# A change to a kernel

A Trainium2 kernel in Tile for eight cores. Each change is traced through the code before it is run; then its result is given, and at the end why.

## The inputs

From the reference program:

~~~python
kernel_name = 'mk_perceiver_d1_seqx_r4_88d1f6'
~~~

The reference program's inputs, by name, type and shape, before any split over the cores:

~~~text
x: bfloat16 [64, 64, 256]
ctx_1024: bfloat16 [64, 256, 256]
L0_xattn_Wq: bfloat16 [256, 1024]
L0_xattn_Wkv: bfloat16 [256, 2048]
L0_xattn_Wo: bfloat16 [1024, 256]
L0_xattn_bo: bfloat16 [256]
L0_attn_Wq: bfloat16 [256, 256]
L0_attn_Wk: bfloat16 [256, 256]
L0_attn_Wv: bfloat16 [256, 256]
L0_attn_ln_gamma: bfloat16 [256]
L0_attn_ln_beta: bfloat16 [256]
L0_ffn_w1: bfloat16 [1024, 256]
L0_ffn_conv_w: bfloat16 [1024, 1, 3]
L0_ffn_conv_b: bfloat16 [1024]
L0_ffn_w2: bfloat16 [256, 1024]
~~~

## The kernel

This version passes the check below.

~~~python
from concourse import bass, mybir
F32 = mybir.dt.float32
BF = mybir.dt.bfloat16
I32 = mybir.dt.int32
ALU = mybir.AluOpType
ACTF = mybir.ActivationFunctionType
AX = mybir.AxisListType
MAGIC = 12582912.0
def input_shard_spec():
    s = ("core_a", "core_b", "hbm")
    return {"x": (s, None, None), "ctx_1024": (s, None, None)}
class Kern:
    def __init__(self, tc, ins, outs):
        self.tc, self.nc, self.ins, self.outs = tc, tc.nc, ins, outs
    def load_weights(self):
        nc, ins, w = self.nc, self.ins, self.wp
        t = {}
        xs, cxs = [], []
        xv = ins["x"][:, :, :].rearrange("b t d -> (b t) d")
        cv = ins["ctx_1024"][:, :, :].rearrange("b (c p) d -> p (b c) d", p=128)
        def pair(i):
            x = w.tile([128, 256], BF, name="x%d" % i)
            nc.sync.dma_start(x[:], xv[i * 128:(i + 1) * 128, :])
            cx = w.tile([128, 4, 256], BF, name="cx%d" % i)
            nc.sync.dma_start(cx[:], cv[:, i * 4:(i + 1) * 4, :])
            xs.append(x)
            cxs.append(cx)
        def mat(nm, src, pat, shape, **kw):
            t[nm] = w.tile(shape, BF, name=nm)
            nc.sync.dma_start(t[nm][:], src.rearrange(pat, p=128))
        pair(0)
        mat("wq", ins["L0_xattn_Wq"][:, :], "(c p) n -> p c n", [128, 2, 1024])
        wkv = ins["L0_xattn_Wkv"][:, :]
        mat("wk", wkv[:, 0:1024], "(c p) n -> p c n", [128, 2, 1024])
        mat("wv", wkv[:, 1024:2048], "(c p) n -> p c n", [128, 2, 1024])
        pair(1)
        mat("wo", ins["L0_xattn_Wo"][:, :], "(j p) n -> p j n", [128, 8, 256])
        for k in ("Wq", "Wk", "Wv"):
            mat("a" + k, ins["L0_attn_" + k][:, :], "(c p) n -> p c n", [128, 2, 256])
        mat("w1", ins["L0_ffn_w1"][:, :], "(j p) n -> p j n", [128, 8, 256])
        for nm, key in (("bo", "L0_xattn_bo"), ("gam", "L0_attn_ln_gamma"), ("bet", "L0_attn_ln_beta")):
            t[nm] = w.tile([128, 256], BF, name=nm)
            nc.sync.dma_start(t[nm][:], ins[key][:].rearrange("(o n) -> o n", o=1).broadcast_to((128, 256)))
        t["cw"] = w.tile([128, 1024, 3], BF, name="cw")
        nc.sync.dma_start(t["cw"][:].rearrange("p c k -> p (c k)"),
                          ins["L0_ffn_conv_w"][:, 0, :].rearrange("(o c) k -> o (c k)", o=1).broadcast_to((128, 3072)))
        self.cbz = w.tile([128, 1024], BF, name="cbz")
        nc.gpsimd.memset(self.cbz[:], 0.0)
        nc.sync.dma_start(self.cbz[0:1, :], ins["L0_ffn_conv_b"][:].rearrange("(o n) -> o n", o=1))
        mat("w2", ins["L0_ffn_w2"][:, :], "(c p) n -> p c n", [128, 2, 1024])
        pair(2)
        pair(3)
        self.t, self.xs, self.cxs = t, xs, cxs
    def consts(self):
        nc, w = self.nc, self.wp
        self.idf = w.tile([128, 128], F32, name="idf")
        nc.gpsimd.memset(self.idf[:], 1.0)
        nc.gpsimd.affine_select(out=self.idf[:], in_=self.idf[:], pattern=[[-1, 128]], base=0,
                                channel_multiplier=1, compare_op=ALU.is_equal, fill=0.0)
        self.idb = w.tile([128, 128], BF, name="idb")
        nc.vector.tensor_copy(self.idb[:], self.idf[:])
        self.ones = w.tile([128, 128], F32, name="ones")
        nc.vector.memset(self.ones[:], 1.0)
        self.halfb = w.tile([128, 128], BF, name="halfb")
        nc.vector.memset(self.halfb[:], 0.5)
        self.mhalf = w.tile([128, 1], F32, name="mhalf")
        nc.vector.memset(self.mhalf[:], -0.5)
        io = w.tile([128, 64], I32, name="io")
        d0 = w.tile([128, 64], F32, name="d0")
        d1 = w.tile([128, 64], F32, name="d1")
        self.dist = w.tile([128, 64], F32, name="dist")
        for b in range(2):
            sl = slice(64 * b, 64 * b + 64)
            nc.gpsimd.iota(io[sl, :], pattern=[[1, 64]], base=0, channel_multiplier=-1)
        nc.vector.tensor_copy(d0[:], io[:])
        nc.vector.tensor_scalar(out=d1[:], in0=d0[:], scalar1=-1.0, scalar2=None, op0=ALU.mult)
        nc.vector.tensor_tensor(out=d0[:], in0=d0[:], in1=d1[:], op=ALU.max)
        nc.vector.tensor_scalar(out=self.dist[:], in0=d0[:], scalar1=1.0 / 1024.0, scalar2=None, op0=ALU.mult)
    def tern_scale(self, src, name):
        nc, w = self.nc, self.wp
        s = w.tile([128, 1], F32, name=name + "_s")
        junk = self.bg.tile([128, 2048], BF, name="junk", tag="PT")
        nc.scalar.activation(out=junk[:], in_=src, func=ACTF.Abs, accum_out=s[:])
        ps = self.bank("n")
        nc.tensor.matmul(ps[:, 0:1], self.ones[:], s[:], start=True, stop=True)
        m = w.tile([128, 1], F32, name=name + "_m")
        nc.vector.tensor_scalar(out=m[:], in0=ps[:, 0:1], scalar1=1.0 / 262144.0, scalar2=1e-5, op0=ALU.mult, op1=ALU.max)
        hp = w.tile([128, 1], F32, name=name + "_hp")
        hn = w.tile([128, 1], F32, name=name + "_hn")
        nc.vector.tensor_scalar(out=hp[:], in0=m[:], scalar1=0.5, scalar2=None, op0=ALU.mult)
        nc.vector.tensor_scalar(out=hn[:], in0=m[:], scalar1=-0.5, scalar2=None, op0=ALU.mult)
        return m, hp, hn
    def ternary(self, src, hp, hn, name, shape):
        nc = self.nc
        a = self.bg.tile(shape, BF, name=name + "_a", tag="th", bufs=3)
        nc.vector.tensor_scalar(out=a[:], in0=src[:], scalar1=hn[:], scalar2=None, op0=ALU.is_lt)
        o = self.bg.tile(shape, BF, name=name + "_t", tag="th", bufs=3)
        nc.vector.tensor_scalar(out=o[:], in0=src[:], scalar1=hp[:], scalar2=None, op0=ALU.is_gt)
        nc.vector.tensor_tensor(out=o[:], in0=o[:], in1=a[:], op=ALU.subtract)
        return o
    def tr(self, out, in_):
        self.nc.tensor.transpose(out, in_, self.idb[:])
    def prep_x(self):
        nc, w, t = self.nc, self.wp, self.t
        self.wkT = w.tile([128, 8, 256], BF, name="wkT")
        for half in range(2):
            ps = self.bank("n", BF)
            for jj in range(4):
                for c in range(2):
                    j = half * 4 + jj
                    self.tr(ps[:, jj * 256 + c * 128: jj * 256 + c * 128 + 128], t["wk"][:, c, j * 128:(j + 1) * 128])
            nc.vector.tensor_copy(self.wkT[:, half * 4:half * 4 + 4, :], ps[:].rearrange("p (j n) -> p j n", j=4))
    def prep_rest(self):
        nc, w, t = self.nc, self.wp, self.t
        self.aT = {}
        for k in ("Wq", "Wk", "Wv"):
            o = w.tile([128, 2, 256], BF, name="T" + k)
            ps = self.bank("a", BF)
            for ic in range(2):
                for oc in range(2):
                    self.tr(ps[:, ic * 256 + oc * 128: ic * 256 + oc * 128 + 128], t["a" + k][:, oc, ic * 128:(ic + 1) * 128])
            nc.vector.tensor_copy(o[:], ps[:, 0:512].rearrange("p (j n) -> p j n", j=2))
            self.aT[k] = o
        yield
        self.m1, hp, hn = self.tern_scale(t["w1"][:].rearrange("p j n -> p (j n)"), "w1s")
        T1 = self.ternary(t["w1"], hp, hn, "w1q", [128, 8, 256])
        yield
        cwc = self.bg.tile([128, 3, 1024], BF, name="cwc", tag="PT")
        nc.scalar.activation(out=cwc[:], in_=t["cw"][:].rearrange("p c k -> p k c"), func=ACTF.Copy, scale=0.5)
        self.w1T = w.tile([128, 3, 2, 1024], BF, name="w1T")
        t1T = self.bg.tile([128, 2, 1024], BF, name="t1T", tag="th", bufs=3)
        for c in range(2):
            ps = self.bank("n", BF)
            for j in range(8):
                self.tr(ps[:, j * 128:(j + 1) * 128], T1[:, j, c * 128:(c + 1) * 128])
            nc.vector.tensor_copy(t1T[:, c], ps[:])
        for k in range(3):
            for c in range(2):
                nc.vector.tensor_tensor(out=self.w1T[:, k, c], in0=t1T[:, c], in1=cwc[:, k], op=ALU.mult)
        yield
        self.m2, hp, hn = self.tern_scale(t["w2"][:].rearrange("p j n -> p (j n)"), "w2s")
        T2 = self.ternary(t["w2"], hp, hn, "w2q", [128, 2, 1024])
        yield
        self.w2T = w.tile([128, 8, 256], BF, name="w2T")
        for half in range(2):
            ps = self.bank("n", BF)
            for jj in range(4):
                for c in range(2):
                    j = half * 4 + jj
                    self.tr(ps[:, jj * 256 + c * 128: jj * 256 + c * 128 + 128], T2[:, c, j * 128:(j + 1) * 128])
            nc.vector.tensor_copy(self.w2T[:, half * 4:half * 4 + 4, :], ps[:].rearrange("p (j n) -> p j n", j=4))
        yield
    def rstd(self, var, tag):
        nc, s = self.nc, self.sm
        rs = s.tile([128, 1], F32, name=tag + "rs")
        ve = s.tile([128, 1], F32, name=tag + "ve")
        nc.vector.tensor_scalar(out=ve[:], in0=var, scalar1=1e-5, scalar2=None, op0=ALU.add)
        nc.gpsimd.tensor_tensor(out=rs[:], in0=ve[:], in1=self.mhalf[:], op=ALU.pow)
        return rs
    def stats(self, src, tag):
        nc, s = self.nc, self.sm
        st = s.tile([128, 6], F32, name=tag + "st")
        nc.vector.bn_stats(out=st[:], in_=src)
        ag = s.tile([128, 2], F32, name=tag + "ag")
        nc.vector.bn_aggr(out=ag[:], in_=st[:])
        return ag
    def ln(self, src, out, tag):
        nc, s = self.nc, self.sm
        st = s.tile([128, 6], F32, name=tag + "st")
        nc.vector.bn_stats(out=st[:], in_=src)
        ag = s.tile([128, 2], F32, name=tag + "ag")
        nc.vector.bn_aggr(out=ag[:], in_=st[:])
        rs = self.rstd(ag[:, 1:2], tag)
        nc.vector.tensor_scalar(out=out, in0=src, scalar1=ag[:, 0:1], scalar2=rs[:], op0=ALU.subtract, op1=ALU.mult)
    def bank(self, tag, dt=F32):
        return self.ps.tile([128, 512] if dt == F32 else [128, 1024], dt, name="ps" + tag, tag=tag, bufs=self.banks[tag])
    def front(self, i, d):
        nc, s, b, t = self.nc, self.sm, self.bg, self.t
        x, cx = self.xs[i], self.cxs[i]
        xn = b.tile([128, 256], BF, name="xn")
        self.ln(x[:], xn[:], "l1")
        cxT = d["cxT"] = b.tile([128, 2, 512], BF, name="cxT")
        pc = self.bank("f", BF)
        for c in range(2):
            for k in range(4):
                self.tr(pc[:, c * 512 + k * 128: c * 512 + (k + 1) * 128], cx[:, k, c * 128:(c + 1) * 128])
        nc.vector.tensor_copy(cxT[:], pc[:].rearrange("p (c n) -> p c n", c=2))
        yield
        xnT = self.trans2(xn, "xnT", "f")
        yield
        qT = b.tile([128, 8, 128], BF, name="qT")
        for hh in range(2):
            ps = self.bank("f")
            for j in range(hh * 4, hh * 4 + 4):
                for c in range(2):
                    nc.tensor.matmul(ps[:, (j % 4) * 128:(j % 4 + 1) * 128], t["wq"][:, c, j * 128:(j + 1) * 128], xnT[:, c, :], start=(c == 0), stop=(c == 1))
            nc.scalar.copy(qT[:, hh * 4:hh * 4 + 4], ps[:].rearrange("p (j n) -> p j n", j=4))
            yield
        qp = d["qp"] = b.tile([128, 2, 2, 8, 2, 64], BF, name="qp")
        for hh in range(2):
            for c in range(2):
                pp = [self.bank("f") for _ in range(2)]
                for j in range(4):
                    for par in range(2):
                        jj = hh * 4 + j
                        nc.tensor.matmul(pp[par][:, j * 128:(j + 1) * 128], self.wkT[par * 64:par * 64 + 64, jj, c * 128:(c + 1) * 128],
                                         qT[par * 64:par * 64 + 64, jj, :], start=True, stop=True)
                for par in range(2):
                    nc.scalar.copy(qp[:, c, hh, par * 4:par * 4 + 4].rearrange("p a b q -> p (a b q)"), pp[par][:])
                yield
        V = d["V"] = b.tile([128, 4, 16, 65], BF, name="V")
        nc.gpsimd.memset(V[:, :, :, 64:65], 1.0)
        for k in range(4):
            for n in range(2):
                ps = self.bank("f")
                for c in range(2):
                    nc.tensor.matmul(ps[:], cxT[:, c, k * 128:(k + 1) * 128], t["wv"][:, c, n * 512:(n + 1) * 512], start=(c == 0), stop=(c == 1))
                nc.scalar.copy(V[:, k, n * 8:n * 8 + 8, 0:64], ps[:].rearrange("p (h d) -> p h d", h=8))
                yield
    def back(self, i, d):
        nc, s, b, t = self.nc, self.sm, self.bg, self.t
        cxT, qp, V, x = d["cxT"], d["qp"], d["V"], self.xs[i]
        xb = b.tile([128, 256], F32, name="xb")
        nc.gpsimd.tensor_tensor(out=xb[:], in0=x[:], in1=t["bo"][:], op=ALU.add)
        PT = b.tile([128, 4, 2, 8, 64], BF, name="PT")
        o = b.tile([128, 16, 64], BF, name="o")
        for hh in range(2):
            for k in range(4):
                ps = self.bank("b")
                for c in range(2):
                    nc.tensor.matmul(ps[:], cxT[:, c, k * 128:(k + 1) * 128], qp[:, c, hh, :, k // 2, :], start=(c == 0), stop=(c == 1))
                nc.scalar.activation(out=PT[:, k, hh].rearrange("p a q -> p (a q)"), in_=ps[:], func=ACTF.Exp, scale=0.125)
                yield
            for g in range(2):
                po = self.bank("b")
                for hl in range(4):
                    h = hh * 8 + g * 4 + hl
                    for bb in range(2):
                        for kc in range(2):
                            nc.tensor.matmul(po[bb * 64:bb * 64 + 64, hl * 65:hl * 65 + 65], PT[:, bb * 2 + kc, hh, (h % 2) * 4 + (h % 8) // 2, :],
                                             V[:, bb * 2 + kc, h, :], start=(kc == 0), stop=(kc == 1))
                pv = po[:, 0:260].rearrange("p (h e) -> p h e", h=4)
                h0 = hh * 8 + g * 4
                r = self.sums[:, i, h0:h0 + 4]
                nc.vector.reciprocal(out=r, in_=pv[:, :, 64])
                nc.vector.tensor_tensor(out=o[:, h0:h0 + 4, :], in0=pv[:, :, 0:64],
                                        in1=r.rearrange("p (h o) -> p h o", o=1).broadcast_to((128, 4, 64)), op=ALU.mult)
                yield
        oT = b.tile([128, 8, 128], BF, name="oT")
        pp = self.bank("b", BF)
        of = o[:].rearrange("p h d -> p (h d)")
        for j in range(8):
            self.tr(pp[:, j * 128:(j + 1) * 128], of[:, j * 128:(j + 1) * 128])
        nc.vector.tensor_copy(oT[:].rearrange("p j n -> p (j n)"), pp[:])
        yield
        pw = self.bank("b")
        for j in range(8):
            nc.tensor.matmul(pw[:, 0:256], oT[:, j], t["wo"][:, j], start=(j == 0), stop=(j == 7))
        x1 = b.tile([128, 256], F32, name="x1")
        nc.vector.tensor_tensor(out=x1[:], in0=pw[:, 0:256], in1=xb[:], op=ALU.add)
        d["x1"] = x1
        yield
    def trans2(self, src, name, tag):
        nc = self.nc
        o = self.bg.tile([128, 2, 128], BF, name=name)
        pp = self.bank(tag, BF)
        for c in range(2):
            self.tr(pp[:, c * 128:(c + 1) * 128], src[:, c * 128:(c + 1) * 128])
        nc.vector.tensor_copy(o[:], pp[:, 0:256].rearrange("p (c n) -> p c n", c=2))
        return o
    def attn(self, i, x1, out):
        nc, s, b, t = self.nc, self.sm, self.bg, self.t
        y = b.tile([128, 256], BF, name="y")
        self.ln(x1[:], y[:], "l2")
        xb = b.tile([128, 256], F32, name="x1b", tag="xb")
        nc.gpsimd.tensor_tensor(out=xb[:], in0=x1[:], in1=t["bet"][:], op=ALU.add)
        yield
        yT = self.trans2(y, "yT", "a")
        yield
        pq = self.bank("a")[:].rearrange("p (a n) -> p a n", a=4)
        for w, k in enumerate(("Wq", "Wk")):
            for ec in range(2):
                for c in range(2):
                    nc.tensor.matmul(pq[:, w * 2 + ec], self.aT[k][:, c, ec * 128:(ec + 1) * 128], yT[:, c], start=(c == 0), stop=(c == 1))
        k2 = b.tile([128, 2, 128], BF, name="k2")
        nc.scalar.copy(k2[:], pq[:, 2:4])
        q2 = b.tile([128, 2, 2, 2, 64], BF, name="q2")
        for par in range(2):
            nc.vector.tensor_scalar(out=q2[:, :, :, par, :], in0=pq[:, 0:2].rearrange("p c (b k) -> p c b k", b=2),
                                    scalar1=self.pmask[:, par:par + 1], scalar2=None, op0=ALU.mult)
        pv = self.bank("a")
        for c in range(2):
            nc.tensor.matmul(pv[:, 0:256], yT[:, c], self.aT["Wv"][:, c, :], start=(c == 0), stop=(c == 1))
        v2 = b.tile([128, 16, 17], BF, name="v2")
        nc.gpsimd.memset(v2[:, :, 16:17], 1.0)
        nc.scalar.copy(v2[:, :, 0:16], pv[:, 0:256].rearrange("p (h d) -> p h d", h=16))
        yield
        S = b.tile([128, 4, 4, 64], F32, name="S", tag="th", bufs=3)
        for i4 in range(4):
            pb = self.bank("a")
            for ec in range(2):
                for bb in range(2):
                    nc.tensor.matmul(pb[bb * 64:bb * 64 + 64, ec * 128:(ec + 1) * 128], k2[i4 * 32:i4 * 32 + 32, ec, bb * 64:bb * 64 + 64],
                                     q2[i4 * 32:i4 * 32 + 32, ec, bb].rearrange("p r k -> p (r k)"), start=True, stop=True,
                                     tile_position=(i4 * 32, bb * 64))
            nc.vector.tensor_tensor(out=S[:, i4], in0=pb[:, 0:256].rearrange("p (e k) -> p e k", e=4),
                                    in1=self.dist[:].rearrange("p (o k) -> p o k", o=1).broadcast_to((128, 4, 64)), op=ALU.mult)
        yield
        P = b.tile([128, 4, 4, 64], BF, name="P2")
        nc.scalar.activation(out=P[:].rearrange("p a b q -> p (a b q)"), in_=S[:].rearrange("p a b q -> p (a b q)"), func=ACTF.Exp)
        yield
        po = self.bank("a")
        for h in range(16):
            ec, i4, par = h // 8, (h % 8) // 2, h % 2
            for bb in range(2):
                bs = slice(bb * 64, bb * 64 + 64)
                nc.tensor.matmul(po[bs, h * 17:(h + 1) * 17], P[bs, i4, ec * 2 + par, :], v2[bs, h, :], start=True, stop=True,
                                 tile_position=(bb * 64, bb * 64))
        pov = po[:, 0:272].rearrange("p (h e) -> p h e", h=16)
        r = self.sums[:, i, 16:32]
        nc.vector.reciprocal(out=r, in_=pov[:, :, 16])
        ao = b.tile([128, 16, 16], F32, name="ao")
        nc.vector.tensor_tensor(out=ao[:], in0=pov[:, :, 0:16], in1=r.rearrange("p (h o) -> p h o", o=1).broadcast_to((128, 16, 16)), op=ALU.mult)
        yield
        af = ao[:].rearrange("p h d -> p (h d)")
        ag = self.stats(af, "l3")
        rs = self.rstd(ag[:, 1:2], "l3")
        nc.vector.scalar_tensor_tensor(out=af, in0=af, scalar=ag[:, 0:1], in1=t["gam"][:], op0=ALU.subtract, op1=ALU.mult)
        x2 = b.tile([128, 256], F32, name="x2")
        nc.vector.scalar_tensor_tensor(out=x2[:], in0=af, scalar=rs[:], in1=xb[:], op0=ALU.mult, op1=ALU.add)
        out.append(x2)
        yield
    def ffn(self, x2, res):
        nc, s, b, t = self.nc, self.sm, self.bg, self.t
        ag = self.stats(x2[:], "l4")
        rs = self.rstd(ag[:, 1:2], "l4")
        z = b.tile([128, 256], F32, name="z")
        nc.vector.tensor_scalar(out=z[:], in0=x2[:], scalar1=ag[:, 0:1], scalar2=None, op0=ALU.subtract)
        am = s.tile([128, 1], F32, name="am")
        nc.vector.tensor_reduce(out=am[:], in_=z[:], axis=AX.X, op=ALU.max, apply_absolute_value=True)
        nc.vector.tensor_scalar(out=am[:], in0=am[:], scalar1=rs[:], scalar2=1e-5, op0=ALU.mult, op1=ALU.max)
        sc = s.tile([128, 1], F32, name="sc")
        nc.vector.reciprocal(out=sc[:], in_=am[:])
        nc.vector.tensor_scalar(out=sc[:], in0=sc[:], scalar1=rs[:], scalar2=127.0, op0=ALU.mult, op1=ALU.mult)
        dq = s.tile([128, 1], F32, name="dq")
        nc.vector.tensor_scalar(out=dq[:], in0=am[:], scalar1=self.m1[:], scalar2=1.0 / 127.0, op0=ALU.mult, op1=ALU.mult)
        nc.vector.tensor_scalar(out=z[:], in0=z[:], scalar1=sc[:], scalar2=MAGIC, op0=ALU.mult, op1=ALU.add)
        zq = b.tile([128, 256], BF, name="zq")
        nc.vector.tensor_scalar(out=zq[:], in0=z[:], scalar1=MAGIC, scalar2=dq[:], op0=ALU.subtract, op1=ALU.mult)
        zT = b.tile([128, 3, 2, 2, 64], BF, name="zT")
        nc.gpsimd.memset(zT[:], 0.0)
        yield
        pp = self.bank("n", BF)
        for c in range(2):
            self.tr(pp[:, c * 128:(c + 1) * 128], zq[:, c * 128:(c + 1) * 128])
        pv = pp[:, 0:256].rearrange("p (c b n) -> p c b n", c=2, b=2)
        nc.vector.tensor_copy(zT[:, 1], pv)
        nc.scalar.copy(zT[:, 0, :, :, 1:64], pv[:, :, :, 0:63])
        nc.vector.tensor_copy(zT[:, 2, :, :, 0:63], pv[:, :, :, 1:64])
        yield
        h = b.tile([128, 1024], F32, name="h", tag="th", bufs=3)
        for n in range(2):
            ns = slice(n * 512, n * 512 + 512)
            ph = self.bank("n")
            nc.tensor.matmul(ph[:], self.halfb[:], self.cbz[:, ns], start=True, stop=False)
            for k in (1, 0, 2):
                for c in range(2):
                    nc.tensor.matmul(ph[:], zT[:, k, c].rearrange("p b n -> p (b n)"), self.w1T[:, k, c, ns], start=False, stop=(k == 2 and c == 1))
            nc.scalar.activation(out=h[:, ns], in_=ph[:], func=ACTF.Tanh)
            nc.vector.scalar_tensor_tensor(out=h[:, ns], in0=h[:, ns], scalar=1.0, in1=ph[:], op0=ALU.add, op1=ALU.mult)
            yield
        am = s.tile([128, 1], F32, name="am2")
        nc.vector.tensor_reduce(out=am[:], in_=h[:], axis=AX.X, op=ALU.max, apply_absolute_value=True)
        nc.vector.tensor_scalar(out=am[:], in0=am[:], scalar1=1e-5, scalar2=1.0 / 127.0, op0=ALU.max, op1=ALU.mult)
        sc = s.tile([128, 1], F32, name="sc2")
        nc.vector.reciprocal(out=sc[:], in_=am[:])
        dq = s.tile([128, 1], F32, name="dq2")
        nc.vector.tensor_tensor(out=dq[:], in0=am[:], in1=self.m2[:], op=ALU.mult)
        hq = b.tile([128, 1024], BF, name="hq")
        hT = b.tile([128, 8, 128], BF, name="hT")
        pp = self.bank("n", BF)[:].rearrange("p (j n) -> p j n", j=8)
        for n in range(2):
            ns = slice(n * 512, n * 512 + 512)
            nc.vector.tensor_scalar(out=h[:, ns], in0=h[:, ns], scalar1=sc[:], scalar2=MAGIC, op0=ALU.mult, op1=ALU.add)
            nc.vector.tensor_scalar(out=hq[:, ns], in0=h[:, ns], scalar1=MAGIC, scalar2=None, op0=ALU.subtract)
            for j in range(4 * n, 4 * n + 4):
                self.tr(pp[:, j], hq[:, j * 128:(j + 1) * 128])
        yield
        nc.vector.tensor_copy(hT[:], pp)
        pf = self.bank("n")
        for j in range(8):
            nc.tensor.matmul(pf[:, 0:256], hT[:, j], self.w2T[:, j], start=(j == 0), stop=(j == 7))
        nc.vector.scalar_tensor_tensor(out=res, in0=pf[:, 0:256], scalar=dq[:], in1=x2[:], op0=ALU.mult, op1=ALU.add)
    def run(self):
        tc, nc = self.tc, self.nc
        with tc.sbuf_pool(name="w", bufs=1) as self.wp, tc.sbuf_pool(name="sm", bufs=3) as self.sm, \
                tc.sbuf_pool(name="bg", bufs=2) as self.bg, tc.psum_pool(name="ps", bufs=1) as self.ps:
            self.banks = {"f": 2, "b": 2, "a": 2, "n": 2}
            self.load_weights()
            self.consts()
            self.pmask = self.wp.tile([128, 2], F32, name="pmask")
            for par in range(2):
                nc.vector.tensor_reduce(out=self.pmask[:, par:par + 1],
                                        in_=self.idf[:].rearrange("p (a r d) -> p a r d", a=4, r=2)[:, :, par, :],
                                        axis=AX.XY, op=ALU.add)
            self.sums = self.wp.tile([128, 4, 32], F32, name="sums")
            mine = [self.wp.tile([128, 256], BF, name="mine%d" % i) for i in range(4)]
            every = [self.wp.tile([128, 8, 256], BF, name="every%d" % i) for i in range(4)]
            ov = self.outs[0][:, :, :].rearrange("(r i b) t d -> i (b t) r d", r=8, i=4)
            with tc.collective(replica_groups=[list(range(8))], shared_outs=[e[:] for e in every], sems=4) as cc:
                ds = [{} for _ in range(4)]
                def chain(i):
                    o = []
                    yield from self.attn(i, ds[i]["x1"], o)
                    yield from self.ffn(o[0], mine[i][:])
                    cc.remote_dma_broadcast_einops(every[i][:], mine[i][:], remote_sem=cc.sems[i], repeat="R p f -> S p R f")
                    cc.wait_inc(cc.sems[i], 16, acquire=[every[i][:]])
                    nc.sync.dma_start(out=ov[i], in_=every[i][:])
                def weave(*gs):
                    gs = list(gs)
                    while gs:
                        for g in list(gs):
                            if next(g, gs) is gs:
                                gs.remove(g)
                self.prep_x()
                weave(self.front(0, ds[0]))
                weave(self.back(0, ds[0]), self.front(1, ds[1]), self.prep_rest())
                weave(chain(0), self.back(1, ds[1]), self.front(2, ds[2]))
                weave(chain(1), self.back(2, ds[2]), self.front(3, ds[3]))
                weave(chain(2), self.back(3, ds[3]))
                weave(chain(3))
def kernel(tc, ins, outs):
    Kern(tc, ins, outs).run()
~~~

## The check

Each version is built for the chip and then run in the instruction-level simulator with its race detector on. The run must end, and the outputs must be finite and agree with the reference within bounds. A version can fail by a data race, a semaphore race, a deadlock, NaN or inf, wrong values, a read of memory that it has not written, or a refusal by the build. The simulator fills memory that was never written with NaN and refuses most reads of bytes that still belong to an earlier tile. Tile gives a tile its slot at its first write; tiles of one tag take their slots in the order in which the code first writes them, while other ready work may be reordered; a deadlock over slots is found when the kernel is built.

## Change 1, to the kernel above

~~~diff
--- before.py
+++ after.py
@@ -78,11 +78,13 @@
         nc.vector.tensor_scalar(out=self.dist[:], in0=d0[:], scalar1=1.0 / 1024.0, scalar2=None, op0=ALU.mult)
     def tern_scale(self, src, name):
         nc, w = self.nc, self.wp
-        s = w.tile([128, 1], F32, name=name + "_s")
-        junk = self.bg.tile([128, 2048], BF, name="junk", tag="PT")
-        nc.scalar.activation(out=junk[:], in_=src, func=ACTF.Abs, accum_out=s[:])
+        s = w.tile([128, 4], F32, name=name + "_s")
+        for q in range(4):
+            junk = self.bg.tile([128, 512], BF, name="junk")
+            nc.scalar.activation(out=junk[:], in_=src[:, q * 512:(q + 1) * 512], func=ACTF.Abs, accum_out=s[:, q:q + 1])
         ps = self.bank("n")
-        nc.tensor.matmul(ps[:, 0:1], self.ones[:], s[:], start=True, stop=True)
+        for q in range(4):
+            nc.tensor.matmul(ps[:, 0:1], self.ones[:], s[:, q:q + 1], start=(q == 0), stop=(q == 3))
         m = w.tile([128, 1], F32, name=name + "_m")
         nc.vector.tensor_scalar(out=m[:], in0=ps[:, 0:1], scalar1=1.0 / 262144.0, scalar2=1e-5, op0=ALU.mult, op1=ALU.max)
         hp = w.tile([128, 1], F32, name=name + "_hp")
@@ -126,7 +128,10 @@
         T1 = self.ternary(t["w1"], hp, hn, "w1q", [128, 8, 256])
         yield
         cwc = self.bg.tile([128, 3, 1024], BF, name="cwc", tag="PT")
-        nc.scalar.activation(out=cwc[:], in_=t["cw"][:].rearrange("p c k -> p k c"), func=ACTF.Copy, scale=0.5)
+        for k in range(3):
+            for c in range(2):
+                cs = slice(c * 512, c * 512 + 512)
+                nc.gpsimd.tensor_scalar(out=cwc[:, k, cs], in0=t["cw"][:, cs, k], scalar1=0.5, scalar2=None, op0=ALU.mult)
         self.w1T = w.tile([128, 3, 2, 1024], BF, name="w1T")
         t1T = self.bg.tile([128, 2, 1024], BF, name="t1T", tag="th", bufs=3)
         for c in range(2):
@@ -177,10 +182,18 @@
     def front(self, i, d):
         nc, s, b, t = self.nc, self.sm, self.bg, self.t
         x, cx = self.xs[i], self.cxs[i]
+        tags = ["f", "f", "n", "f", "f", "a"] if i == 0 else ["f"]
+        nb = [0]
+        def bank(dt=F32):
+            nb[0] += 1
+            return self.bank(tags[nb[0] % len(tags)], dt)
+        def evac(dst, src):
+            self.evn += 1
+            (nc.vector.tensor_copy if self.evn % (2, 4, 8, 8)[i] == 0 else nc.scalar.copy)(dst, src)
         xn = b.tile([128, 256], BF, name="xn")
         self.ln(x[:], xn[:], "l1")
         cxT = d["cxT"] = b.tile([128, 2, 512], BF, name="cxT")
-        pc = self.bank("f", BF)
+        pc = bank(BF)
         for c in range(2):
             for k in range(4):
                 self.tr(pc[:, c * 512 + k * 128: c * 512 + (k + 1) * 128], cx[:, k, c * 128:(c + 1) * 128])
@@ -190,32 +203,32 @@
         yield
         qT = b.tile([128, 8, 128], BF, name="qT")
         for hh in range(2):
-            ps = self.bank("f")
+            ps = bank()
             for j in range(hh * 4, hh * 4 + 4):
                 for c in range(2):
                     nc.tensor.matmul(ps[:, (j % 4) * 128:(j % 4 + 1) * 128], t["wq"][:, c, j * 128:(j + 1) * 128], xnT[:, c, :], start=(c == 0), stop=(c == 1))
-            nc.scalar.copy(qT[:, hh * 4:hh * 4 + 4], ps[:].rearrange("p (j n) -> p j n", j=4))
+            evac(qT[:, hh * 4:hh * 4 + 4], ps[:].rearrange("p (j n) -> p j n", j=4))
             yield
         qp = d["qp"] = b.tile([128, 2, 2, 8, 2, 64], BF, name="qp")
         for hh in range(2):
             for c in range(2):
-                pp = [self.bank("f") for _ in range(2)]
+                pp = [bank() for _ in range(2)]
                 for j in range(4):
                     for par in range(2):
                         jj = hh * 4 + j
                         nc.tensor.matmul(pp[par][:, j * 128:(j + 1) * 128], self.wkT[par * 64:par * 64 + 64, jj, c * 128:(c + 1) * 128],
                                          qT[par * 64:par * 64 + 64, jj, :], start=True, stop=True)
                 for par in range(2):
-                    nc.scalar.copy(qp[:, c, hh, par * 4:par * 4 + 4].rearrange("p a b q -> p (a b q)"), pp[par][:])
+                    evac(qp[:, c, hh, par * 4:par * 4 + 4].rearrange("p a b q -> p (a b q)"), pp[par][:])
                 yield
         V = d["V"] = b.tile([128, 4, 16, 65], BF, name="V")
         nc.gpsimd.memset(V[:, :, :, 64:65], 1.0)
         for k in range(4):
             for n in range(2):
-                ps = self.bank("f")
+                ps = bank()
                 for c in range(2):
                     nc.tensor.matmul(ps[:], cxT[:, c, k * 128:(k + 1) * 128], t["wv"][:, c, n * 512:(n + 1) * 512], start=(c == 0), stop=(c == 1))
-                nc.scalar.copy(V[:, k, n * 8:n * 8 + 8, 0:64], ps[:].rearrange("p (h d) -> p h d", h=8))
+                evac(V[:, k, n * 8:n * 8 + 8, 0:64], ps[:].rearrange("p (h d) -> p h d", h=8))
                 yield
     def back(self, i, d):
         nc, s, b, t = self.nc, self.sm, self.bg, self.t
@@ -409,25 +422,43 @@
             ov = self.outs[0][:, :, :].rearrange("(r i b) t d -> i (b t) r d", r=8, i=4)
             with tc.collective(replica_groups=[list(range(8))], shared_outs=[e[:] for e in every], sems=4) as cc:
                 ds = [{} for _ in range(4)]
-                def chain(i):
-                    o = []
-                    yield from self.attn(i, ds[i]["x1"], o)
-                    yield from self.ffn(o[0], mine[i][:])
-                    cc.remote_dma_broadcast_einops(every[i][:], mine[i][:], remote_sem=cc.sems[i], repeat="R p f -> S p R f")
-                    cc.wait_inc(cc.sems[i], 16, acquire=[every[i][:]])
-                    nc.sync.dma_start(out=ov[i], in_=every[i][:])
-                def weave(*gs):
-                    gs = list(gs)
-                    while gs:
-                        for g in list(gs):
-                            if next(g, gs) is gs:
-                                gs.remove(g)
+                self.evn = 0
+                def fronts():
+                    for i in range(4):
+                        yield from self.front(i, ds[i])
+                        ds[i]["front"] = True
+                def backs():
+                    for i in range(4):
+                        while "qp" not in ds[i] or "V" not in ds[i]:
+                            yield
+                        yield from self.back(i, ds[i])
+                def attns():
+                    for i in range(4):
+                        while "x1" not in ds[i] or not self.ready:
+                            yield
+                        o = []
+                        yield from self.attn(i, ds[i]["x1"], o)
+                        ds[i]["x2"] = o[0]
+                def ffns():
+                    for i in range(4):
+                        while "x2" not in ds[i]:
+                            yield
+                        yield from self.ffn(ds[i]["x2"], mine[i][:])
+                        cc.remote_dma_broadcast_einops(every[i][:], mine[i][:], remote_sem=cc.sems[i], repeat="R p f -> S p R f")
+                        cc.wait_inc(cc.sems[i], 16, acquire=[every[i][:]])
+                        nc.sync.dma_start(out=ov[i], in_=every[i][:])
+                def prep():
+                    yield from self.prep_rest()
+                    self.ready = True
+                self.ready = False
                 self.prep_x()
-                weave(self.front(0, ds[0]))
-                weave(self.back(0, ds[0]), self.front(1, ds[1]), self.prep_rest())
-                weave(chain(0), self.back(1, ds[1]), self.front(2, ds[2]))
-                weave(chain(1), self.back(2, ds[2]), self.front(3, ds[3]))
-                weave(chain(2), self.back(3, ds[3]))
-                weave(chain(3))
+                F, B, A, N, P = fronts(), backs(), attns(), ffns(), prep()
+                for _ in range(8):
+                    next(F)
+                live = [N, A, B, F, P]
+                while live:
+                    for g in list(live):
+                        if next(g, live) is live:
+                            live.remove(g)
 def kernel(tc, ins, outs):
     Kern(tc, ins, outs).run()
~~~

### Trace

1. The diff, hunk by hunk.
- `tern_scale`: `s` grows to [128,4]; `junk` becomes a [128,512] BF tile with its own tag in `bg` (2 slots); one Abs activation becomes four; one matmul becomes a group of four into `ps[:, 0:1]`.
- `prep_rest`: one scalar-engine copy of `cw` into `cwc` becomes six `nc.gpsimd.tensor_scalar` calls.
- `front`: banks rotate over `f`, `n`, `a` for i=0; `evac` picks the vector or scalar engine by `self.evn`.
- `run`: `chain` and `weave` are replaced by five generators N, A, B, F, P, run round-robin after eight `next(F)`, with gates on `ds` keys and `self.ready`.

2. `tern_scale`. The source is viewed as [128,2048]; q=0 covers 0:512, q=1 512:1024, q=3 1536:2048, so all columns are covered. Each activation fills one column of `s`, and the four matmuls accumulate all four: start at q=0, stop at q=3. Does any other group open in that bank meanwhile? The four are written consecutively into one tile of tag `n`, and the Trainium skill states that matmuls complete in program order, so the sum is the same total. Closed.

3. Space. `junk` adds 2 x 1024 B, and the total is close to the limit, so it is added up.
- Pool `w`: wq, wk, wv, wo 16384; aW* 3072; w1 4096; bo/gam/bet 1536; cw 6144; cbz 2048; w2 4096; x and cx 10240; idf, idb, ones, halfb, io, d0, d1, dist 2560; wkT 4096; T* 3072; w1T 12288; w2T 4096; mine 2048; every 16384. Sum 92160. `sums` 512 and ten small tiles at 32 B add 832.
- Pool `bg`, per slot: xn 512, cxT 2048, xnT 512, qT 2048, qp 8192, V 8320, xb 1024, PT 8192, o 2048, oT 2048, x1 1024, y 512, yT 512, k2 512, q2 1024, v2 544, P2 2048, ao 1024, x2 1024, z 1024, zq 512, zT 1536, hq 2048, hT 2048, junk 1024 = 51360. Doubled 102720; `th` adds 3 x 4096 = 12288.
- Pool `sm`: 22 tags x 3 x 32 = 2112.
- Total 210112 B against about 208 KiB (about 212,800 B). It fits by about 2,700 B.

4. `cwc`. For k=2, c=1: `cwc[:, 2, 512:1024]` reads `t["cw"][:, 512:1024, 2]`, 512 elements each side. Both operands are in SBUF, so the rule that GpSimd cannot reach PSUM is not touched. The six calls cover [3,1024]. The reader, the `w1T` product on the vector engine, follows in program order. Closed.

5. `evac` and the banks. `self.evn = 0` is set before any `next(F)`; the generators are lazy. Sources are PSUM and destinations SBUF, on the vector or scalar engine, both allowed to read PSUM. Tags for i=0 start at index 1: f, n, f, f, a, f, ... and all have two banks. `pp` takes two tiles; with the tags two deep, both fit together, even where both are `f`. The total stays at eight banks.

6. The gates. `attns` waits on `x1` and `self.ready`; `x1` is put in `d` after its write is issued. `ready` follows the whole of `prep_rest`, so `aT`, `w1T`, `m1`, `m2`, `w2T` exist before `attn` and `ffn`. `x2` is published after `attn` ends. These close.

7. The remaining gate: `while "qp" not in ds[i] or "V" not in ds[i]: yield`. When are those keys set? `front` has `V = d["V"] = b.tile([128, 4, 16, 65], BF, name="V")` before the loop that fills V. So the key appears when the tile is named, with only part of it written. `ds[i]["front"] = True` is set after `front` ends, but no printed line reads it. Does F stay ahead of B anyway?

8. Count of `front(0)` yields: 1 after cxT, 2 after xnT, 3 and 4 for qT, 5 to 8 for qp, then 9 to 16 for V in the order (k,n) = 00, 01, 10, 11, 20, 21, 30, 31. `for _ in range(8): next(F)` stops at yield 8: qp is complete, V not yet named.

9. Rounds, in the order N, A, B, F, P:
- Round 1: B finds no "V" and yields. F does step 9: names V, memsets column 64, writes k=0, n=0.
- Round 2: B starts `back(0)`: xb, score k=0, exp. F writes (0,1).
- Round 3: B score k=1. F writes (1,0).
- Round 4: B score k=2. F writes (1,1).
- Round 5: B score k=3. F writes (2,0).
- Round 6: B runs g=0, before F moves to (2,1).

10. What does g=0 read? `V[:, bb * 2 + kc, h, :]` with h = 0..3, bb = 0,1, kc = 0,1, so k = 0..3. Heads 0..3 belong to n=0, columns 0:64 plus the ones column. Written by then for n=0: k = 0, 1, 2. `V[:, 3, 0:8, 0:64]` is written by step 15, which F reaches in round 7. At bb=1, kc=1 the matmul therefore reads `V[:, 3, 0, 0:64]` with no write in front of it; only element 64 is set.

11. Can scheduling repair it? Dependencies follow the order in which the code issues accesses. The matmul on k=3 comes first, so the later evacuation into that range is ordered after the read, as a write after a read. No reordering puts it before. V(0) is the first tile of its tag, so the slot holds no old values that could pass as data: the bytes are the simulator's fill for unwritten memory.

12. The other new orders, briefly. Round 7: g=1 reads heads 4..7 at k=3 n=0, again before F's step 15 in that round. For later i the same gate leaves the same kind of lag. PT and `cwc` share a tag with two slots: PT(0) in round 2, `cwc` in round 3, and `cwc` is released by the w1T products of the same step, before PT(1) is needed. `th` is shared by P's tiles, then S and h, whose generators are gated by `ready`. No cycle over slots shows.

13. Weighing. Space, engines, accumulation and slots close. The one fault is the gate on the key "V", which opens when the tile is named and not when it is filled: `back(0)` reads `V[:, 3, 0:4, 0:64]` one round before its write is issued, on every schedule. The likely first report is a read of never-written memory; should the read itself go unreported, NaN would pass through `po` into `o`. The forecast is failure by an unwritten read.

Verdict before the run: it reads memory that it has not written, or goes out of bounds (chance of passing: 3 in 100).

### Result

The version read memory that it had not written, or went out of bounds.

~~~text
concourse.bass_interp.WorkerFailure: Worker process crashed during simulation: 1 (exit code 1), 2 (exit code 1), 3 (exit code 1), 4 (exit code 1), 5 (exit code 1), 6 (exit code 1), 7 (exit code 1), 8 (exit code 1)
Worker 1 raised RuntimeError: Attempt to read data for sbuf tensor V_304 (id: 57) accessed memory that's partially uninitialized
(The other workers' errors are in this exception's `raised`, and on stderr.)
~~~

## Trying a fix

Steps 7 to 10 found this fault. The message's V_304 is likely V of front(0), read while partially uninitialized at k = 3. The key "qp" also appears before its tile is filled. The gate has to wait for the unread key "front", set after both are filled.

~~~diff
--- before.py
+++ after.py
@@ -430,5 +430,5 @@
                 def backs():
                     for i in range(4):
-                        while "qp" not in ds[i] or "V" not in ds[i]:
+                        while "front" not in ds[i]:
                             yield
                         yield from self.back(i, ds[i])
~~~

F sets "front" for i = 0 in round 9, so back(0) runs in rounds 10 to 23, after all eight V evacuations. The risk is slots: front(2) starts in round 25, after the last reads of back(0); front(3) starts in round 41, after back(1) ends in round 39. cwc takes its PT slot in round 3 and PT(0) follows in round 10. Space is unchanged. A hidden second fault remains possible, but a pass is likely. Chance of passing: 90 in 100.

The patched version passed the check.

The run confirms that no unwritten read is left and that the slots and values hold in the simulator; the patched version was not run on a chip. The gate on "front" cures the fault. It gives up issuing the hh=0 scores of `back(i)` among the V fills of `front(i)`, though those scores read no V; `back(i)` still alternates with `front(i + 1)`. The gate on "x1" needs no mending: its key follows the write.

## Why change 1 failed

The deciding rule is that dependencies follow the order in which the code issues accesses: a read issued before its write gets no dependency on that write.

The kernel before the change ran `weave(self.front(0, ds[0]))` to its end before `back(0)`, and each later front one weave ahead. A chip would be harmed too, multiplying whatever the slot held (not run).

The trace in hindsight. The forecast of the first run was right, by the right cause. Steps 7 to 10 decided it. Recounted, the 210112 B total, the bank order f, n, f, f, a, f and the rounds hold, and so does step 12's lag for later i: V is named in round 1 + 16i and `back(i)` starts in round 2 + 16i.

The failing run settled nothing about the values later in the run. A deadlock over slots would have been found at the build, and that version reached the simulation, so step 12's closing on slots holds for it. The patched version keeps all the other lines of the change and passed, which supports the closings in steps 2 to 6 in the simulator. Its rounds for `back` differ, so its slots rest on its own run.

To carry over. When a fixed sequence of generators becomes a round-robin gated on dictionary keys, check whether each key is set when the tile is named or when its last block is written, and count rounds until the first reader needs each block.
